# Transformer layer: rotary windowed attention plus top-2 mixture of eight experts

A Trainium2 kernel in Tile, and a series of changes to it. Each change is traced through the code, then its result is given.

Sixteen units of 512 tokens are normalized by `norm`, transposed into `xnT` and gated, while `run` walks 32 sequences in four sub-turns each, computing row maxima in `high`, exponentials in `less`, and weighted sums in `values`. A generator `beside` is advanced once per `turn`; it finishes the start-up, steps the remaining norms within a budget `room`, routes tokens in `NG` groups, scatters rows to DRAM, and then emits the expert blocks and the final adds. TensorE fills PSUM tiles of `ps_m`, `ps_s` and `ps_y`, ScalarE and VectorE drain them, GpSimd does side work queued through `att.then`, and the queues move rows. Under `manual_schedule` each engine takes its instructions in the order of the code, and a tile whose tag has no free slot waits until every access to the earlier holder is done.

## The inputs

The reference program's inputs, by name, type and shape:

~~~text
L0_attn_x: float32 [32, 256, 128]
L0_attn_Wqkv: float32 [384, 128]
L0_attn_Wproj: float32 [128, 128]
L0_attn_bproj: float32 [128]
L0_ffn_gate_w: float32 [8, 128]
L0_ffn_gate_b: float32 [8]
L0_ffn_w1: float32 [8, 128, 512]
L0_ffn_b1: float32 [8, 512]
L0_ffn_w2: float32 [8, 512, 128]
L0_ffn_b2: float32 [8, 128]
~~~

## The kernel

This version passes the check below. Parts that the changes do not touch are left out, as marked.

~~~python
import math
from contextlib import ExitStack
import numpy as np
import concourse.bass as bass
import concourse.tile as tile
from concourse import mybir
from concourse.masks import make_identity
from concourse._compat import with_exitstack
F32 = mybir.dt.float32
I32 = mybir.dt.int32
BF16 = mybir.dt.bfloat16
AF = mybir.ActivationFunctionType
ALU = mybir.AluOpType
AX = mybir.AxisListType
PSUM = bass.MemoryType.PSUM
P = 128
NH = 16
HD = 8
WIN = 64
T = 256
NE = 8
EPS = 1e-5
ROPE_BASE = 10000.0
NEG = -1.0e30
TB = 512
NT = TB // P
BT = 256
NF, NHB, NHU = 57, 21, 14
NB = NF + NHB
HT = BT // 2
ER = 8192 + HT
NI = NHB - NHU
NG = 2
HB = 64
NR = HB + 12
C_COS = 0
C_SIN = 256
C_HEAD = 512
C_MQ = 516
C_MK = 772
C_PICK = 964
C_PRE = 1220
C_TIE = 1348
C_NUM = 1356
C_BASE = 1364
NQ = 8192 // P // NG + 1
C_RUN = C_BASE + NE
C_BLK = C_RUN + NQ * NE
C_AT = C_BLK + NB
C_ROW = C_AT + NB
C_VOID = C_ROW + 128
C_ALL = C_VOID + 15
ROW = 130
def constants():
    f = np.float32
    c = np.zeros((P, C_ALL), f)
    p = np.arange(P)
    e = np.arange(NE)
    c[:, C_PRE : C_PRE + P] = p[:, None] < p[None, :]
    c[:, C_TIE : C_TIE + NE] = NE - e
    c[:, C_HEAD : C_HEAD + 4] = (p % 4)[:, None] == np.arange(4)[None, :]
    c[:, C_NUM : C_NUM + NE] = e
    n = np.arange(NB)
    c[:, C_BLK : C_BLK + NB] = np.where(n < NF, n, n - NF)
    c[:, C_AT : C_AT + NB] = np.where(n < NF, BT * n, HT * (n - NF - NHU) + NE * ER)
    c[:, C_ROW : C_ROW + 128] = p[:, None] + P * np.arange(128)[None, :]
    c[:, C_BASE : C_BASE + NE] = ER * e
    c[:, C_RUN : C_RUN + NQ * NE] = np.arange(NQ * NE) % NQ > 0
    c[:, C_VOID : C_VOID + 15] = 2 * 8192 + HT * np.arange(15)[None, :] + p[:, None]
    r = (p % HB)[:, None]
    k = np.arange(2 * HB)[None, :]
    ok = (k >= r) & (k <= r + WIN)
    c[:, C_MQ : C_MQ + 2 * HB] = np.where(ok & (k >= HB), f(0), f(NEG))
    c[:, C_MQ + 2 * HB : C_MQ + 4 * HB] = np.where(ok, f(0), f(NEG))
    q = np.arange(HB)[None, :]
    c[:, C_MK : C_MK + HB] = np.where(q >= r, f(0), f(NEG))
    c[:, C_MK + HB : C_MK + 2 * HB] = np.where(q <= r, f(0), f(NEG))
    c[:, C_MK + 2 * HB : C_MK + 3 * HB] = NEG
    for i in range(4):
        at = C_PICK + HB * i
        c[:HB, at : at + HB] = np.eye(HB, dtype=f)
        c[HB + 3 * i : HB + 3 * i + 3, at : at + HB] = 1
    half = HD // 2
    inv = f(1.0) / f(ROPE_BASE) ** (np.arange(half, dtype=f) / f(half))
    freq = np.arange(T, dtype=f)[None, :] * inv[p % 32 // 8][:, None]
    c[:, C_COS : C_COS + T] = np.cos(freq)
    c[:, C_SIN : C_SIN + T] = np.sin(freq) * np.where(p % 8 < 4, f(-1), f(1))[:, None]
    return c, np.zeros((P, 2 * P), f)
@with_exitstack
def tile_layer(
    ctx: ExitStack,
    tc: tile.TileContext,
    x: bass.AP,
# ... lines 94 to 105 left out
):
    nc = tc.nc
    B, _, D = x.shape
    H = w1.shape[2]
    NHC = H // P
    NU = B * T // TB
    NN = NU * NT
    GN = NN // NG
    WROW = H + NHC * D + D
    xf = x.rearrange("b t d -> (b t) d")
    of = out.rearrange("b t d -> (b t) d")
    keep = ctx.enter_context(tc.tile_pool(name="keep", bufs=1))
    def kept(name, shape, dtype=F32):
        return keep.tile(shape, dtype, tag=name, name=name)
    EN = mybir.EngineType
    ctx.enter_context(
        tc.manual_schedule(engines={EN.PE, EN.DVE, EN.Activation, EN.SP, EN.Pool})
    )
    pools = ExitStack()
    def pool(name, bufs, **kw):
        return pools.enter_context(tc.tile_pool(name=name, bufs=bufs, **kw))
    fixed, work = pool("fixed", 1), pool("work", 2)
    ps_m, ps_s = pool("ps_m", 3, space=PSUM), pool("ps_s", 1, space=PSUM)
    ps_y = pool("ps_y", 1, space=PSUM)
    early = ExitStack()
    xnp = early.enter_context(tc.tile_pool(name="xnp", bufs=1))
    small = early.enter_context(tc.tile_pool(name="small", bufs=2))
    xns = [xnp.tile([P, NT, ROW], F32, tag=f"xn{u}", name=f"xn{u}") for u in range(NU)]
    raw = ExitStack()
    rawp = raw.enter_context(tc.tile_pool(name="raw", bufs=1))
    ident = kept("ident", [P, P])
    make_identity(nc, ident)
    c = kept("c", [P, C_ALL])
    wqkv_n = rawp.tile([P, 3, D], F32, tag="wqkv_n", name="wqkv_n")
    gw_n = rawp.tile([NE, D], F32, tag="gw_n", name="gw_n")
    wproj_n = rawp.tile([P, D], F32, tag="wproj_n", name="wproj_n")
    gb = kept("gb", [P, NE])
    b1_n = kept("b1_n", [NE, H])
    b2_n = rawp.tile([NE, D], F32, tag="b2_n", name="b2_n")
    bp_n = rawp.tile([NE, D], F32, tag="bp_n", name="bp_n")
# ... lines 146 to 148 left out
    nc.scalar.dma_start(out=b2_n, in_=b2)
    xs = [kept(f"x{u}", [P, NT, D]) for u in range(NU)]
    def load_x(u, tiles=slice(0, NT)):
        at = u * TB
        nc.sync.dma_start(
            out=xs[u][:, tiles, :],
            in_=xf[at + tiles.start * P : at + tiles.stop * P, :].rearrange(
                "(n p) d -> p n d", p=P
            ),
        )
    load_x(0, slice(0, 2))
    nc.sync.dma_start(out=wqkv_n, in_=wqkv.rearrange("(t p) c -> p t c", p=P))
    nc.sync.dma_start(out=c[:, 0:C_MQ], in_=cst[:, 0:C_MQ])
    load_x(0, slice(2, 4))
    nc.sync.dma_start(out=c[:, C_MQ:C_PICK], in_=cst[:, C_MQ:C_PICK])
    load_x(1)
    nc.sync.dma_start(out=c[:, C_PICK:C_ALL], in_=cst[:, C_PICK:C_ALL])
    nc.sync.dma_start(out=wproj_n, in_=wproj)
    load_x(2)
    def loads_late():
        for u in range(3, NU):
            yield False
            load_x(u)
            if u == 3:
                nc.sync.dma_start(out=b1_n, in_=b1)
    xs_d = tc.dram_tile([NE * ER + NI * HT, ROW], F32, name="xs_d")
    ys_d = tc.dram_tile([2 * B * T + (NE + NI) * HT, D], F32, name="ys_d")
    w_d = tc.dram_tile([NE, P, WROW], F32, name="w_d")
    b2_d = tc.dram_tile([NE, D], F32, name="b2_d")
    cos = c[:, C_COS : C_COS + T].unsqueeze(1).to_broadcast([P, 2, T])
    sin = c[:, C_SIN : C_SIN + T].unsqueeze(1).to_broadcast([P, 2, T])
    wT = kept("wT", [P, 3, D])
    gwT = kept("gwT", [P, NE])
    wpT = kept("wpT", [P, D])
    nhalf = kept("nhalf", [P, NT])
    w_all = kept("w_all", [P, NN, NE])
    goes = kept("goes", [P, 2, NN, 2], I32)
# ... lines 186 to 189 left out
    b1_b = kept("b1_b", [P, NHC, NB])
    ones = kept("ones", [P, P])
    xnT = [kept(f"xnT{u}", [P, TB]) for u in range(NU)]
    def weights(misc):
        pw = misc("pw")
        for t in range(3):
            nc.tensor.transpose(pw[:, t * D : (t + 1) * D], wqkv_n[:, t, :], ident)
        for t in (1, 0):
            natural = pw[:, t * D : (t + 1) * D].rearrange(
                "p (i s d) -> p i d s", i=4, s=4
            )
            nc.vector.tensor_copy(
                wT[:, t, :].rearrange("p (i d s) -> p i d s", i=4, d=HD), natural
            )
        nc.vector.tensor_copy(wT[:, 2, :], pw[:, 2 * D : 3 * D])
    def weights_gates(misc):
        pw2 = misc("pw2")
        nc.tensor.matmul(pw2[:, 0:NE], lhsT=gw_n, rhs=ident[0:NE, 0:NE], start=True, stop=True)
        nc.vector.tensor_copy(gwT, pw2[:, 0:NE])
    def weights_late(misc):
        pw3 = misc("pw3")
        nc.tensor.transpose(pw3[:, 0:D], wproj_n, ident)
        nc.vector.tensor_copy(wpT, pw3[:, 0:D])
        nc.vector.tensor_add(b2_n, b2_n, bp_n)
        nc.sync.dma_start(out=b2_d[:, :], in_=b2_n)
    mq = kept("mq", [P, 2, 2 * HB], BF16)
    unit = kept("unit", [P, P], BF16)
    unit2 = kept("unit2", [P, HB], BF16)
    pick_i = kept("pick_i", [NR, 4, HB], BF16)
    own, nxt, non = (slice(C_MK + HB * n, C_MK + HB * (n + 1)) for n in range(3))
    def masks():
        nc.vector.tensor_copy(
            mq, c[:, C_MQ : C_MQ + 4 * HB].rearrange("p (n k) -> p n k", n=2)
        )
        nc.vector.tensor_copy(unit2[0:HB, :], ident[0:HB, 0:HB])
        nc.vector.tensor_copy(unit2[HB:P, :], ident[HB:P, HB:P])
    def masks_late():
        nc.vector.tensor_copy(unit, ident)
        nc.vector.tensor_copy(
            pick_i, c[0:NR, C_PICK : C_PICK + 4 * HB].rearrange("p (i k) -> p i k", i=4)
        )
    def norm(u, lo=0, hi=NT):
        tiles, nt, name = slice(lo, hi), hi - lo, f"{u}_{lo}"
        st = small.tile([P, NT, 6], F32, tag="st", name=f"st{name}")
        mv = small.tile([P, NT, 2], F32, tag="mv", name=f"mv{name}")
        for n in range(nt):
            if n % 2 == 0:
                yield True
            nc.vector.bn_stats(st[:, n, :], xs[u][:, lo + n, :])
            nc.vector.bn_aggr(mv[:, n, :], st[:, n, :])
        ve = small.tile([P, NT], F32, tag="ve", name=f"ve{name}")
        nc.vector.tensor_scalar_add(ve[:, 0:nt], mv[:, 0:nt, 1], EPS)
        rstd = small.tile([P, NT], F32, tag="rstd", name=f"rstd{name}")
        att.then(
            lambda: nc.gpsimd.tensor_tensor(rstd[:, 0:nt], ve[:, 0:nt], nhalf[:, 0:nt], ALU.pow)
        )
        yield False
        off = small.tile([P, NT], F32, tag="off", name=f"off{name}")
        nc.vector.scalar_tensor_tensor(
            off[:, 0:nt], mv[:, 0:nt, 0], -1.0, rstd[:, 0:nt], ALU.mult, ALU.mult
        )
        xn = xns[u]
        for n in range(nt):
            if n == 2 and u > 1:
                yield False
            nc.scalar.activation(
                xn[:, lo + n, 0:D], xs[u][:, lo + n, :], AF.Identity,
                bias=off[:, n : n + 1], scale=rstd[:, n : n + 1],
            )
        yield False
        pt = misc(f"pt{name}")
        for n in range(nt):
            nc.tensor.transpose(pt[:, n * P : (n + 1) * P], xn[:, lo + n, 0:D], ident)
        nc.scalar.copy(xnT[u][:, lo * P : hi * P], pt[:, 0 : nt * P])
        yield False
        pg = misc(f"pg{name}")
        for n in range(nt):
            nc.tensor.matmul(
                pg[:, n * NE : (n + 1) * NE], lhsT=xnT[u][:, (lo + n) * P : (lo + n + 1) * P],
                rhs=gwT, start=True, stop=True,
            )
        nc.vector.tensor_add(
            w_all[:, u * NT + lo : u * NT + hi, :],
            pg[:, 0 : nt * NE].rearrange("p (n e) -> p n e", e=NE),
            gb.unsqueeze(1).to_broadcast([P, nt, NE]),
        )
    def route(g, rt, misc):
        tiles = slice(g * GN, (g + 1) * GN)
        def temp(name, shape, dtype=F32):
            return rt.tile(shape, dtype, tag=name, name=f"{name}_{g}")
        def wide(a):
            return a.unsqueeze(2).to_broadcast([P, GN, NE])
# ... lines 282 to 338 left out
    def blocks(rt, misc):
        yield False
        def temp(name, shape, dtype=F32):
            return rt.tile(shape, dtype, tag=name, name=name)
        after, base = run[:, :, GN], c[:, C_BASE : C_BASE + NE]
        def steps_of(name, more, size):
            n_i = temp(f"{name}_i", [P, NE], I32)
            nc.vector.scalar_tensor_tensor(n_i, after, float(more), base, ALU.add, ALU.subtract)
            nc.vector.tensor_single_scalar(
                n_i, n_i, size.bit_length() - 1, ALU.arith_shift_right
            )
            n = temp(name, [P, NE])
            nc.vector.tensor_copy(n, n_i)
            return n
# ... lines 353 to 355 left out
        def bounds(n, count):
            nc.vector.tensor_tensor_scan(
                f[:, n + 1, :], ones[:, 0:NE], count, 0.0, ALU.mult, ALU.add
            )
            nc.vector.tensor_sub(f[:, n, :], f[:, n + 1, :], count)
# ... lines 361 to 418 left out
    def numbers(u, k):
        nc.gpsimd.tensor_copy(
            xns[u][:, :, D:].bitcast(I32), goes[:, k, u * NT : (u + 1) * NT, :]
        )
    def spread_tile(n, k):
        spread.append(
            nc.gpsimd.indirect_dma_start(
                out=xs_d,
                out_offset=bass.IndirectOffsetOnAxis(ap=slot[:, n, k : k + 1], axis=0),
                in_=xns[n // NT][:, n % NT, :],
                in_offset=None,
            )
        )
    def apart(transfers, name):
        transfers = [t.ins for t in transfers]
        for t in transfers:
            tc.add_to_no_dep_group(name, t)
        for t in transfers:
            tc.declare_no_dep(t, group=name, reason="rows of their own")
    class Attention:
# ... lines 439 to 450 left out
        def then(self, work):
            self.later.append(work)
        def flush(self):
            for work in self.later:
                work()
            self.later.clear()
        def clear(self, n):
            fixed = self.fixed
            def put(a, value):
                if n == 0:
                    nc.gpsimd.memset(a, value)
                else:
                    some = ident[:, 0:1].to_broadcast(a.shape)
                    nc.scalar.activation(a, some, AF.Identity, bias=value, scale=0.0)
            vst = fixed.tile([P, 3, 4, 2, 32], F32, tag=f"vst{n}", name=f"vst{n}")
            put(vst.rearrange("p n i o k -> p (n i o k)"), 1.0)
            self.vsts.append(vst)
            if n > 0:
                km = fixed.tile([P, 4, HB + T], F32, tag=f"km{n}", name=f"km{n}")
                put(km.rearrange("p s t -> p (s t)"), 0.0)
                self.kms.append(km)
            qm = fixed.tile([P, 4, T], F32, tag=f"qm{n}", name=f"qm{n}")
            put(qm.rearrange("p s t -> p (s t)"), 0.0)
            self.qms.append(qm)
        def masks(self, n):
            yield False
            fixed = self.fixed
            pair = []
            self.rss.append(pair)
            for o, kinds in enumerate(((own, nxt, own, nxt), (non, own, nxt, own))):
                rs = fixed.tile([NR, 4, T], BF16, tag=f"rs{n}{o}", name=f"rs{n}{o}")
                for j, kind in enumerate(kinds):
                    nc.scalar.copy(
                        rs[0:HB, :, j * HB : (j + 1) * HB],
                        c[0:HB, kind].unsqueeze(1).to_broadcast([HB, 4, HB]),
                    )
                pair.append(rs)
                yield False
        def misc(self, name, dtype=F32):
            return self.ps_m.tile(
                [P, 2048 // mybir.dt.size(dtype)], dtype, tag="misc", name=name
            )
        def project(self, u, t, halves=slice(0, 2), alone=False):
            name = f"{'qk'[t]}{u}_{halves.start}"
            a = self.misc(f"p{name}")
            to = slice(halves.start * T, halves.stop * T)
            nc.tensor.matmul(a[:, to], lhsT=wT[:, t, :], rhs=xnT[u][:, to], start=True, stop=True)
            if (u, t) not in self.half:
                self.half[u, t] = [
                    self.work.tile(
                        [P, 2, T], F32, tag=("qT", "kT")[t], name=f"r{name}", bufs=2 + t
                    ),
                    self.work.tile([P, 2, T], F32, tag="rot", name=f"rot{name}"),
                ]
            ra, rb = (x[:, halves, :] for x in self.half[u, t])
            nc.vector.stream_shuffle(
                rb.rearrange("p b t -> p (b t)"), a[:, to], [n ^ 4 for n in range(32)]
            )
            if alone:
                nc.vector.tensor_mul(rb, rb, sin[:, halves, :])
            else:
                self.then(lambda: nc.gpsimd.tensor_mul(rb, rb, sin[:, halves, :]))
            nc.vector.tensor_mul(
                ra, a[:, to].rearrange("p (b t) -> p b t", t=T), cos[:, halves, :]
            )
        def sum(self, u, t, halves=slice(0, 2)):
            ra, rb = self.half[u, t]
            nc.vector.tensor_add(ra[:, halves, :], ra[:, halves, :], rb[:, halves, :])
            self.qk[u, t] = ra
        def alone(self, z, t, queues=(nc.sync,)):
            a = self.qk[z // 2, t][:, z % 2, :]
            to = (self.qms, self.kms)[t][z % 3]
            at = HB * t
            for s in range(4):
                queues[s % len(queues)].dma_start(
                    out=to[s::4, s, at : at + T], in_=a[s::4, :]
                )
        def alone_first(self):
            a = self.qk[0, 1][:, 0, :]
            for s in range(4):
                nc.scalar.activation(
                    self.kms[0][:, s, HB:], a, AF.Identity,
                    scale=c[:, C_HEAD + s : C_HEAD + s + 1],
                )
        def warm(self, n):
            self.warmed.append(n)
            ps = self.misc(f"warm{len(self.warmed)}")
            some = ident.bitcast(BF16)
            for k in range(n):
                nc.tensor.matmul(
                    ps, lhsT=some[:, 0:P], rhs=some[:, 0:P].unsqueeze(1).to_broadcast([P, 4, P]),
                    start=True, stop=True, skip_group_check=True,
                )
        def v(self, z):
            u, t0 = z // 2, z % 2 * T
            pv = self.misc(f"pv{z}")
            for n in range(2):
                nc.tensor.matmul(
# ... lines 549 to 551 left out
                )
            for rows, tiles, frm in (
                (slice(0, P), slice(0, 2), slice(0, 2)),
                (slice(0, HB), slice(2, 3), slice(1, 2)),
                (slice(HB, P), slice(2, 3), slice(0, 1)),
            ):
                flat = self.vsts[z % 3][rows, tiles].rearrange("p n i o k -> p (n i o k)")
                step = flat.ap[-1][0]
                n = tiles.stop - tiles.start
# ... lines 561 to 569 left out
        def high(self, z, m, ip):
            q, km = self.qk[z // 2, 0][:, z % 2, :], self.kms[z % 3]
            ps = self.ps_s.tile([P, 2, 4, P], F32, tag="sh", name=f"sh{z}_{m}{ip}")
            def masks():
                for ii in range(2):
                    half = slice(HB * ii, HB * ii + HB)
                    for h in range(2):
                        which = 0 if m == 0 and h == 0 else 1
                        nc.tensor.matmul(
                            ps[HB * h : HB * h + HB, ii, :, :],
                            lhsT=unit2[half, :],
                            rhs=mq[half, which, :].unsqueeze(1).to_broadcast([HB, 4, 2 * HB]),
                            start=True, stop=False, skip_group_check=True,
                        )
            def scores():
                for h in range(2):
                    t = 2 * m + h
                    for ii in range(2):
                        r = slice(32 * (2 * ip + ii), 32 * (2 * ip + ii) + 32)
                        nc.tensor.matmul(
                            ps[HB * h : HB * h + HB, ii, :, :],
                            lhsT=q[r, t * HB : (t + 1) * HB],
                            rhs=km[r, :, t * HB : (t + 2) * HB],
                            start=False, stop=True, skip_group_check=True,
                        )
                        yield
            def drain():
                if (m, ip) == (0, 0):
                    self.seqs[z] = dict(
                        mx=self.work.tile([P, 2, 4, 4], F32, tag="mx", name=f"mx{z}")
                    )
                mx = self.seqs[z]["mx"][:, m, 2 * ip : 2 * ip + 2, :]
                nc.vector.tensor_reduce(mx, ps, AX.X, ALU.max, negate=True)
                self.past.append(mx[0:1, 0, 0:1])
            return masks, scores, drain
        def parts(self, z):
            mx = self.seqs[z]["mx"]
            pc = self.work.tile([P, 2, 4, 4, 3], BF16, tag="pc", name=f"pc{z}")
            at = [pc[:, :, :, :, n].rearrange("p m s i -> p m i s") for n in range(3)]
            rest = self.work.tile([P, 2, 4, 4], F32, tag="rest", name=f"rest{z}")
# ... lines 610 to 614 left out
            self.past.append(pc[0:1, 0, 0, 0, 2:3])
        def parts_rows(self, z, both=False):
            pc = self.seqs[z]["pc"]
            pm = self.misc(f"pm{z}", BF16)
            for s in range(4):
                for m in range(2):
                    nc.tensor.transpose(
                        pm[HB:NR, s * T + m * P : s * T + m * P + P],
                        pc[:, m, s, :, :].rearrange("p i n -> p (i n)"), unit,
                    )
            for n, rs in enumerate(self.rss[z % 2]):
                (nc.vector.tensor_copy if both and n else nc.scalar.copy)(
                    rs[HB:NR, :, :], pm[HB:NR, :].rearrange("p (s t) -> p s t", s=4)
                )
        def less(self, z, n, ip, tag="sl"):
            k, qm, rs = self.qk[z // 2, 1][:, z % 2, :], self.qms[z % 3], self.rss[z % 2]
            ps = self.ps_s.tile([P, 2, 4, P], F32, tag=tag, name=f"sl{z}_{n}{ip}")
            def masks():
                for ii in range(2):
                    for e in range(2):
                        nc.tensor.matmul(
                            ps[HB * e : HB * e + HB, ii, :, :],
                            lhsT=pick_i[:, 2 * ip + ii, :],
                            rhs=rs[e][:, :, n * P : (n + 1) * P],
                            start=True, stop=False, skip_group_check=True,
                        )
            def scores():
                does = ((0, 0, 0, P), (1, 1, HB, P)) if n == 0 else (
                    (0, 2, 0, P), (1, 1, 0, HB), (1, 3, HB, P))
                for e, kt, lo, hi in does:
                    for ii in range(2):
                        r = slice(32 * (2 * ip + ii), 32 * (2 * ip + ii) + 32)
                        nc.tensor.matmul(
                            ps[HB * e : HB * e + HB, ii, :, lo:hi],
                            lhsT=k[r, kt * HB : (kt + 1) * HB],
                            rhs=qm[r, :, n * P + lo : n * P + hi],
                            start=False, stop=True, skip_group_check=True,
                        )
                        yield
            def drain():
                pr = self.work.tile([P, 2, 4, P], F32, tag="pr", name=f"pr{z}_{n}{ip}", bufs=3)
                nc.scalar.activation(pr, ps, AF.Exp, scale=1.0 / math.sqrt(HD))
                self.seqs[z]["pr", n, ip] = pr
            return masks, scores, drain
        def values(self, z, n):
            q = self.seqs[z]
            py = self.ps_y.tile([P, 4, P], F32, tag="y", name=f"y{z}_{n}")
            for tile_, lo, hi in ((0, 0, P),) if n == 0 else ((2, 0, HB), (1, HB, P)):
                for o in range(2):
                    for i in range(4):
                        nc.tensor.matmul(
                            py[32 * i : 32 * i + 32, 2 * o : 2 * o + 2, lo:hi],
                            lhsT=self.vsts[z % 3][:, tile_, i, o, :],
                            rhs=q["pr", n, i // 2][:, i % 2, 2 * o : 2 * o + 2, lo:hi],
                            start=True, stop=True, skip_group_check=True,
                        )
            if n == 0:
                q["yt"] = self.work.tile([P, 4, 8, 32], F32, tag="yt", name=f"yt{z}", bufs=1)
            nc.vector.transpose(
                q["yt"][:, :, 4 * n : 4 * n + 4, :].rearrange("p s n k -> p s (n k)"), py
            )
            if n == 0:
                self.past.append(q["yt"][0:1, 0, 0, 0:1])
        def divide(self, z):
            flat = self.seqs[z]["yt"].rearrange("p s n k -> p (s n k)")
            step = flat.ap[-1][0]
            def view(at, ap):
                return bass.AP(
                    tensor=flat.tensor, offset=flat.offset + at * step,
                    ap=[flat.ap[0]] + [[x * step, y] for x, y in ap],
                )
            rc = self.work.tile([P, 4, 8], F32, tag="rc", name=f"rc{z}")
            nc.vector.reciprocal(rc, view(30, [(248, 4), (32, 8)]))
            yn = self.work.tile([P, 8, 4, HD], F32, tag="yn", name=f"yn{z}", bufs=1)
            nc.vector.tensor_mul(
                yn.rearrange("p n s d -> p s n d"),
                view(0, [(264, 4), (32, 8), (1, HD)]),
                rc.unsqueeze(3).to_broadcast([P, 4, 8, HD]),
            )
            yT = self.work.tile([P, T], F32, tag="yT", name=f"yT{z}")
            nc.vector.transpose(yT, yn.rearrange("p n s d -> p (n s d)"))
            self.seqs[z]["yT"] = yT
            self.past.append(yT[0:1, 0:1])
        def end(self, z):
            u, b, yT = z // 2, z % 2, self.seqs.pop(z)["yT"]
            po = self.misc(f"pj{z}")
            for n in range(2):
                nc.tensor.matmul(
                    po[:, n * D : (n + 1) * D], lhsT=yT[:, n * P : (n + 1) * P], rhs=wpT,
                    start=True, stop=True,
                )
            xb = xs[u][:, 2 * b : 2 * b + 2, :]
            nc.vector.tensor_add(xb, po[:, 0 : 2 * D].rearrange("p (n d) -> p n d", d=D), xb)
            self.past.append(xb[0:1, 0, 0:1])
            self.ended.add(z)
            if u in self.added:
                self.out(z)
        def out(self, z):
            u, b = z // 2, z % 2
            nc.sync.dma_start(
                out=of[z * T : (z + 1) * T, :].rearrange("(n p) d -> p n d", p=P),
                in_=xs[u][:, 2 * b : 2 * b + 2, :],
            )
        def run(self, beside):
            us = self.us
            first, stop = 2 * us[0], 2 * us[-1] + 2
            def live(y):
                return first <= y < stop
            def together(*works):
                works = [w for w in works if w is not None]
                for w in works:
                    w[0]()
                going = [w[1]() for w in works]
                while going:
                    going = [g for g in going if next(g, going) is not going]
                for w in reversed(works):
                    w[2]()
            def turn(z, r):
                self.now = z, r
                next(beside, None)
                self.flush()
                self.past.clear()
            for z in range(first, stop):
                for r in range(4):
                    lz, ln = (z - 2, 1) if r < 2 else (z - 1, 0)
                    together(
                        self.less(lz, ln, 1 - r % 2) if live(lz) else None,
                        self.high(z, r // 2, r % 2),
                    )
                    if z < first + 3:
                        self.warm(4 if z == first else 3 if (z, r) < (first + 1, 2) else 2)
                    u = z // 2 + 1
                    more = u in us
                    if r == (z == 1) and z % 2 and more:
                        self.sum(u, 1)
                    if r == 0:
                        if live(z - 2):
                            self.values(z - 2, 0)
                        if live(z - 1):
                            self.parts_rows(z - 1)
                    if z == 1 and r == 0:
                        self.project(u, 1)
                    if r == 1 and z and more:
                        self.project(u, 1 - z % 2)
                    if r == 1 and live(z + 1):
                        self.alone(z + 1, 1)
                    if r == 2:
                        if live(z - 2):
                            self.values(z - 2, 1)
                            self.divide(z - 2)
                        self.alone(z, 0)
                    if r == 3:
                        if z % 2 and more:
                            self.sum(u, 0)
                        self.parts(z)
                        self.v(z)
                        if live(z - 2):
                            self.end(z - 2)
                    turn(z, r)
            def single(z, n, ip):
                masks, scores, drain = self.less(z, n, ip, "sl" if ip else "sh")
                masks()
                for _ in scores():
                    pass
                drain()
            y, z = stop - 2, stop - 1
            single(y, 1, 1)
            self.parts_rows(z, True)
            single(y, 1, 0)
            self.values(y, 0)
            turn(stop, 0)
            single(z, 0, 1)
            single(z, 0, 0)
            self.values(y, 1)
            self.divide(y)
            turn(stop, 1)
            single(z, 1, 1)
            self.end(y)
            single(z, 1, 0)
            self.values(z, 0)
            turn(stop, 2)
            self.values(z, 1)
            self.divide(z)
            self.end(z)
            for _ in beside:
                pass
    att = Attention(list(range(NU)), (work, ps_m, ps_y, ps_s, fixed))
    misc = att.misc
    nc.gpsimd.memset(nhalf, -0.5)
    att.kms.append(fixed.tile([P, 4, HB + T], F32, tag="km0", name="km0"))
    nc.gpsimd.memset(att.kms[0][:, :, 0:HB], 0.0)
    att.clear(0)
    nc.gpsimd.memset(ones, 1.0)
    first = [norm(0, 2 * h, 2 * h + 2) for h in range(2)]
    sides = [slice(h, h + 1) for h in range(2)]
    att.warm(11)
    for _ in range(2):
        next(first[0])
    att.flush()
    next(first[0])
    weights(misc)
    att.warm(3)
    next(first[0])
    for _ in range(2):
        next(first[1])
    att.flush()
    masks()
    next(first[1])
    att.project(0, 1, sides[0], alone=True)
    att.sum(0, 1, sides[0])
    att.alone_first()
    att.project(0, 0, sides[0], alone=True)
    att.sum(0, 0, sides[0])
    att.warm(6)
    second = norm(1)
    def opening():
        next(first[1])
        att.project(0, 1, sides[1], alone=True)
        att.sum(0, 1, sides[1])
        att.clear(1)
        yield
        att.project(0, 0, sides[1])
        for _ in range(3):
            next(second)
        yield
        att.sum(0, 0, sides[1])
        next(second)
        weights_gates(misc)
        masks_late()
        for _ in att.masks(0):
            pass
        yield
        next(second)
        weights_late(misc)
        for g in first:
            for _ in g:
                pass
        att.clear(2)
        nc.gpsimd.tensor_copy(
            goes[:, :, :, 0], c[:, C_ROW : C_ROW + 2 * NN].rearrange("p (k n) -> p k n", k=2)
        )
        raw.close()
        yield
    def experts():
        with (
            tc.tile_pool(name="wt", bufs=5) as wt,
            tc.tile_pool(name="hid", bufs=2) as hid,
            tc.tile_pool(name="io", bufs=2) as io,
        ):
            def load(b):
                e = nc.sync.value_load(exps[0:1, 0, b : b + 1], min_val=0, max_val=NE - 1)
                n = 2 if b < NF else 1
                end = NE * ER - HT if b < NF else NE * ER + NI * HT
                r = nc.sync.value_load(
                    exps[0:1, 1, b : b + 1], min_val=0, max_val=end - n * P
                )
                x = wt.tile([P, 2, ROW], F32, tag="xg", name=f"xg{b}")[:, 0:n]
                nc.sync.dma_start(
                    out=x, in_=xs_d[bass.ds(r, n * P), :].rearrange("(p n) d -> p n d", n=n)
                )
                w = wt.tile([P, WROW], F32, tag="w", name=f"w{b}")
                nc.sync.dma_start(
                    out=w, in_=w_d[bass.ds(e, 1), :, :].rearrange("o p d -> (o p) d")
                )
                return x, w
            def turn(b, x):
                n = x.shape[1]
                pt = misc(f"pxg{b}")[:, 0 : n * P]
                for j in range(n):
                    nc.tensor.transpose(pt[:, j * P : (j + 1) * P], x[:, j, 0:D], ident)
                xT = io.tile([P, BT], F32, tag="xT", name=f"xgT{b}")[:, 0 : n * P]
                nc.vector.tensor_copy(xT, pt)
                at = io.tile([P, 2, 2], I32, tag="at", name=f"at{b}", bufs=4)[:, 0:n]
                nc.vector.tensor_copy(at, x[:, :, D:].bitcast(I32))
                return xT, at
            def up(b, xT, w):
                t = xT.shape[1]
                h = hid.tile([P, NHC, BT], F32, tag="h", name=f"h{b}")[:, :, 0:t]
                for k, tag in ((0, "sh"), (2, "sl")):
                    ph = ps_s.tile([P, 2, 4, P], F32, tag=tag, name=f"ph{b}_{k}").rearrange(
# ... lines 895 to 908 left out
            def down(b, h, w, at):
                m = at.shape[1]
                z = w[:, H : H + NHC * D].rearrange("p (k d) -> p k d", d=D)
                po = ps_y.tile([P, 4, P], F32, tag="y", name=f"po{b}").rearrange(
# ... lines 913 to 920 left out
                y = io.tile([P, 2, D], F32, tag="y", name=f"yg{b}", bufs=4)[:, 0:m]
# ... lines 922 to 938 left out
            for b in range(NF):
                order.append(b)
                while (n + 1) * NF <= (b + 1) * NHB:
                    order.append(NF + n)
                    n += 1
            assert sorted(order) == list(range(NB))
            ahead = [load(b) for b in order[:4]]
            yield
            yield
            (xT, at), last = turn(order[0], ahead[0][0]), None
            for n, b in enumerate(order):
                x, w = ahead.pop(0)
                now, to = xT, at
                if n + 1 < NB:
                    xT, at = turn(order[n + 1], ahead[0][0])
                h = up(b, now, w)
                if last is not None:
                    down(*last)
                if n + 4 < NB:
                    ahead.append(load(order[n + 4]))
                last = (b, h, w, to)
            down(*last)
    def collect():
        for k in range(2):
            for u in range(NU):
                yield
                at = k * B * T + u * TB
                nc.gpsimd.dma_start(
                    out=xs[u], in_=ys_d[at : at + TB, :].rearrange("(n p) d -> p n d", p=P),
                    accum_op=ALU.add,
                )
                if k:
                    att.added.add(u)
                    for z in (2 * u, 2 * u + 1):
                        if z in att.ended:
                            att.out(z)
    def beside():
        yield from opening()
        rt = early.enter_context(tc.tile_pool(name="rt", bufs=1))
        void = rt.tile([P, NE, ROW], F32, tag="void", name="void")
        nc.gpsimd.memset(void, 0.0)
        def fill(first, n):
            at = C_VOID + first
            nc.gpsimd.tensor_copy(void[:, 0:n, D].bitcast(I32), c[:, at : at + n])
        def pack():
            for e in range(NE):
                yield False
                nc.sync.dma_start(out=w_d[e, :, 0:H], in_=w1[e])
                nc.sync.dma_start(
                    out=w_d[e, :, H : H + NHC * D].rearrange("p (k d) -> p k d", d=D),
                    in_=w2[e].rearrange("(k p) d -> p k d", p=P),
                )
                yield False
                nc.sync.dma_start(
                    out=w_d[e, :, H + NHC * D :], in_=b2_d[e : e + 1, :].to_broadcast([P, D])
                )
        def fills():
            yield False
            fill(0, NE)
            for e in range(NE):
# ... lines 999 to 1009 left out
        def scatters():
            for g in range(NG):
                while g not in slots:
                    yield
                for n in range(2 * GN):
# ... lines 1015 to 1019 left out
                    if n % 2:
                        yield
        going = [["norm1", second, False]]
        finished = {"norm0"}
        def begin(name, steps, urgent=False):
            entry = [name, steps, next(steps)]
            going.insert(0, entry) if urgent else going.append(entry)
        def go_on(entry):
            entry[2] = next(entry[1], None)
            if entry[2] is None:
                finished.add(entry[0])
                going.remove(entry)
        rows = NE * ER
        fill(NE, NI)
        spread.append(
            nc.sync.dma_start(
                out=xs_d[rows : rows + NI * HT, :].rearrange("(j p) d -> p j d", p=P),
                in_=void[:, 0:NI],
            )
        )
        transfers = scatters()
        u, g, last = 2, 0, False
        while next(transfers, transfers) is not transfers:
            z, r = att.now
            if (z, r) == (1, 0):
                begin("loads", loads_late())
            if (z, r) == (1, 1):
                begin("masks1", att.masks(1))
            if (z, r) == (3, 0):
                begin("pack", pack())
            room = ((2, 2, 0, 0) if z == 0 else (1, 1, 0, 1) if z % 2 else (2, 1, 0, 1))[r]
            light = [e for e in going if e[2] is False]
            for entry in light:
                go_on(entry)
            while room > 0:
                due = [e for e in going if e[2] is True and e not in light]
                if due:
                    go_on(due[0])
                elif u < NU:
                    begin(f"norm{u}", norm(u))
                    u += 1
                    continue
                else:
                    break
                room -= 1
            if g < NG and all(f"norm{n}" in finished for n in range(NU // NG * (g + 1))):
                begin(f"route{g}", route(g, rt, misc), urgent=True)
                g += 1
            slots.extend(n for n in range(NG) if f"route{n}" in finished and n not in slots)
            if len(slots) == NG and not last:
                begin("blocks", blocks(rt, misc))
                last = True
            if "blocks" in finished and "fills" not in [e[0] for e in going] + list(finished):
                begin("fills", fills())
            yield
        assert not going, going
        apart(spread, "spread")
        early.close()
        yield from experts()
        apart(returned, "returned")
        yield from collect()
    att.run(beside())
    pools.close()
_INS = [
    "L0_attn_x", "L0_attn_Wqkv", "L0_attn_Wproj", "L0_attn_bproj", "L0_ffn_gate_w",
    "L0_ffn_gate_b", "L0_ffn_w1", "L0_ffn_b1", "L0_ffn_w2", "L0_ffn_b2",
]
_OUTS = [((32, 256, 128), "float32")]
def kernel(**inputs):
    import concourse.bacc as _bacc
    import concourse.tile as _tile
    from concourse.bass_utils import run_bass_kernel_spmd as _run
    nc = _bacc.Bacc("TRN2", target_bir_lowering=False, num_devices=1)
    arrays, args = {}, []
    given = {name: np.ascontiguousarray(inputs[name]) for name in _INS}
    given["const_cols"], given["const_experts"] = constants()
    for name, a in given.items():
        arrays[f"in_{name}_dram"] = a
        args.append(
            nc.dram_tensor(
# ... lines 1100 to 1102 left out
    for i, (shape, dtype) in enumerate(_OUTS):
        dt = mybir.dt.from_np(np.dtype(dtype))
        args.append(nc.dram_tensor(f"out_{i}_dram", shape, dt, kind="ExternalOutput").ap())
    with _tile.TileContext(nc) as tc:
# ... lines 1107 to 1110 left out
~~~

## The check

Each version is built for the chip and then run in the instruction-level simulator with its race detector on. The run must end, and the outputs must be finite and agree with the reference within bounds. A version can fail by a data race (a PSUM bank conflict among them), a semaphore race, a deadlock, NaN or inf, wrong values, a read of memory that it has not written, or a refusal by the build. The simulator fills memory that was never written with NaN and refuses most reads of bytes that still belong to an earlier tile. Tile gives a tile its slot at its first write; tiles of one tag take their slots in the order in which the code first writes them, while other ready work may be reordered; a deadlock over slots is found when the kernel is built.

## Change 1, to the kernel above

~~~diff
--- before.py
+++ after.py
@@ -838,18 +838,18 @@
             next(second)
         yield
         att.sum(0, 0, sides[1])
-        next(second)
         weights_gates(misc)
+        for _ in range(2):
+            next(second)
+        for g in first:
+            for _ in g:
+                pass
+        yield
         masks_late()
         for _ in att.masks(0):
             pass
-        yield
-        next(second)
+        att.clear(2)
         weights_late(misc)
-        for g in first:
-            for _ in g:
-                pass
-        att.clear(2)
         nc.gpsimd.tensor_copy(
             goes[:, :, :, 0], c[:, C_ROW : C_ROW + 2 * NN].rearrange("p (k n) -> p k n", k=2)
         )
~~~

The change reorders `opening`, taking two steps of `second` and the rest of `first` right after `weights_gates` and moving `masks_late` and `att.masks(0)` into the last step, with `att.clear(2)` ahead of `weights_late` there. Two things are to be checked: whether `gwT` and the `rstd` of `norm(1)` are written before the advanced steps read them, and whether `unit`, `pick_i` and `rss[0]` are written before `parts_rows(0)` and the first `less` use them.

`weights_gates` now stands ahead of the first users of `gwT`: the fifth step of each `first` generator, whose `pg` matmuls take `rhs=gwT`, follows it in the same segment. The `rstd` of `norm(1)` is queued by the third `next(second)`, in the segment before, and `turn(0, 1)` calls `self.flush()` after that segment yields, so the `pow` is emitted there. The two steps in the next segment are the fourth, which reads `rstd` for `off` and `xn`, and the fifth, which transposes that `xn` into `xnT[1]`. The project of unit 1 comes at `z == 1, r == 0`, two turns on.

`masks_late`, `att.masks(0)` and `att.clear(2)` run in the last segment, inside `turn(0, 3)`. `parts_rows(0)` is called at `z = 1, r = 0`, and the first live `less` is `less(0, 0, 1)` at `z = 1, r = 2`, so `unit`, `pick_i` and `rss[0]` are written ahead of both. `kms[2]` is first wanted by `alone(2, 1)` at `z = 1, r = 1`, and `weights_late` still reads `wproj_n` before `raw.close()`.

Verdict: it passes the check.

Result: the version passed the check.

## Change 2, to the kernel above

~~~diff
--- before.py
+++ after.py
@@ -815,25 +815,24 @@
     weights(misc)
     att.warm(3)
     next(first[0])
-    for _ in range(2):
-        next(first[1])
-    att.flush()
+    next(first[1])
+    att.warm(2)
     masks()
-    next(first[1])
+    att.clear(0)
     att.project(0, 1, sides[0], alone=True)
     att.sum(0, 1, sides[0])
+    next(first[1])
     att.alone_first()
     att.project(0, 0, sides[0], alone=True)
     att.sum(0, 0, sides[0])
-    att.warm(6)
+    att.project(0, 1, sides[1])
+    att.flush()
     second = norm(1)
     def opening():
-        next(first[1])
-        att.project(0, 1, sides[1], alone=True)
         att.sum(0, 1, sides[1])
+        att.project(0, 0, sides[1])
         att.clear(1)
-        yield
-        att.project(0, 0, sides[1])
+        nc.gpsimd.memset(ones, 1.0)
         for _ in range(3):
             next(second)
         yield
~~~

The change rearranges the start-up, advancing `first[1]` in fewer steps, projecting the second half of the keys earlier, adding an `att.clear(0)` call and removing one yield from `opening`. Two things are to be checked: whether the second half of `xnT[0]` is written before `project(0, 1, sides[1])` reads it, and whether `vsts`, `qms` and their slots in `fixed` still serve each `z % 3` after both `att.clear(0)` calls.

`norm(0, 2, 4)` reaches `nc.scalar.copy(xnT[u][:, lo * P : hi * P], ...)` on its fourth `next`: nothing, statistics, `off` with `xn`, then the transposes. Only two calls of `next(first[1])` stand before `att.project(0, 1, sides[1])`, whose matmul reads columns 256 to 511 of `xnT[0]`; the rest come in `for g in first`, inside `opening`. Those columns are read unwritten. That is a fault of the run, and the build settles slots before any run.

The two `att.clear(0)` calls write two tiles of tag `vst0`, and `fixed` has one slot per tag. `append` makes them `vsts[0]` and `vsts[1]`. The first is read by `values` for z = 0, 3, up to 30, so its slot is held until `values(30, 1)`. The second tile's `memset` waits for that slot. `values(1, 0)` reads `vsts[1]` and waits for the `memset`. Under `manual_schedule` TensorE takes its instructions in the order of the code, so `values(30, 1)` waits behind `values(1, 0)`. The circle is closed.

Verdict: it deadlocks.

Result: the version deadlocked.

~~~text
DeadlockException: Deadlock detected!
Tile vst0_238 (needed by I-239, InstMemset from kernel.py::461) is waiting for a slot of tag 'vst0' (without tag= or offset=, a tile's tag is its name) of pool 'fixed' (bufs=1); all of that tag's slots are held by vst0_184.
Tile sh0_10_359 (needed by I-360, InstMatmult from kernel.py::578) is waiting for a slot of tag 'sh' of pool 'ps_s' (bufs=1); all of that tag's slots are held by sh0_01_318.
If the tiles on a line above must be live at the same time, raise bufs= for their tag or give some of them another tag.
  line 1105, in kernel: with _tile.TileContext(nc) as tc:
~~~

## Change 3, to the kernel above

~~~diff
--- before.py
+++ after.py
@@ -30,7 +30,7 @@
 HT = BT // 2
 ER = 8192 + HT
 NI = NHB - NHU
-NG = 2
+NG = 4
 HB = 64
 NR = HB + 12
 C_COS = 0
@@ -43,9 +43,8 @@
 C_TIE = 1348
 C_NUM = 1356
 C_BASE = 1364
-NQ = 8192 // P // NG + 1
 C_RUN = C_BASE + NE
-C_BLK = C_RUN + NQ * NE
+C_BLK = C_RUN + 17 * NE
 C_AT = C_BLK + NB
 C_ROW = C_AT + NB
 C_VOID = C_ROW + 128
@@ -65,7 +64,7 @@
     c[:, C_AT : C_AT + NB] = np.where(n < NF, BT * n, HT * (n - NF - NHU) + NE * ER)
     c[:, C_ROW : C_ROW + 128] = p[:, None] + P * np.arange(128)[None, :]
     c[:, C_BASE : C_BASE + NE] = ER * e
-    c[:, C_RUN : C_RUN + NQ * NE] = np.arange(NQ * NE) % NQ > 0
+    c[:, C_RUN : C_RUN + 17 * NE] = np.arange(17 * NE) % 17 > 0
     c[:, C_VOID : C_VOID + 15] = 2 * 8192 + HT * np.arange(15)[None, :] + p[:, None]
     r = (p % HB)[:, None]
     k = np.arange(2 * HB)[None, :]
@@ -129,7 +128,7 @@
     ps_y = pool("ps_y", 1, space=PSUM)
     early = ExitStack()
     xnp = early.enter_context(tc.tile_pool(name="xnp", bufs=1))
-    small = early.enter_context(tc.tile_pool(name="small", bufs=2))
+    small = early.enter_context(tc.tile_pool(name="small", bufs=4))
     xns = [xnp.tile([P, NT, ROW], F32, tag=f"xn{u}", name=f"xn{u}") for u in range(NU)]
     raw = ExitStack()
     rawp = raw.enter_context(tc.tile_pool(name="raw", bufs=1))
@@ -230,15 +229,33 @@
         )
     def norm(u, lo=0, hi=NT):
         tiles, nt, name = slice(lo, hi), hi - lo, f"{u}_{lo}"
-        st = small.tile([P, NT, 6], F32, tag="st", name=f"st{name}")
         mv = small.tile([P, NT, 2], F32, tag="mv", name=f"mv{name}")
-        for n in range(nt):
-            if n % 2 == 0:
-                yield True
-            nc.vector.bn_stats(st[:, n, :], xs[u][:, lo + n, :])
-            nc.vector.bn_aggr(mv[:, n, :], st[:, n, :])
         ve = small.tile([P, NT], F32, tag="ve", name=f"ve{name}")
-        nc.vector.tensor_scalar_add(ve[:, 0:nt], mv[:, 0:nt, 1], EPS)
+        if u < 2:
+            st = small.tile([P, NT, 6], F32, tag="st", name=f"st{name}")
+            for n in range(nt):
+                if n % 2 == 0:
+                    yield True
+                nc.vector.bn_stats(st[:, n, :], xs[u][:, lo + n, :])
+                nc.vector.bn_aggr(mv[:, n, :], st[:, n, :])
+            nc.vector.tensor_scalar_add(ve[:, 0:nt], mv[:, 0:nt, 1], EPS)
+        else:
+            xn = xns[u]
+            for n in range(nt):
+                if n % 2 == 0:
+                    yield True
+                nc.scalar.activation(
+                    xn[:, n, 0:D], xs[u][:, n, :], AF.Identity, accum_out=mv[:, n, 0:1]
+                )
+            nc.vector.tensor_scalar_mul(mv[:, :, 0], mv[:, :, 0], -1.0 / D)
+            for n in range(nt):
+                if n % 2 == 0:
+                    yield False
+                nc.scalar.activation(
+                    xn[:, n, 0:D], xs[u][:, n, :], AF.Square, bias=mv[:, n, 0:1],
+                    accum_out=mv[:, n, 1:2],
+                )
+            nc.vector.tensor_scalar(ve, mv[:, :, 1], 1.0 / D, EPS, ALU.mult, ALU.add)
         rstd = small.tile([P, NT], F32, tag="rstd", name=f"rstd{name}")
         att.then(
             lambda: nc.gpsimd.tensor_tensor(rstd[:, 0:nt], ve[:, 0:nt], nhalf[:, 0:nt], ALU.pow)
@@ -246,12 +263,10 @@
         yield False
         off = small.tile([P, NT], F32, tag="off", name=f"off{name}")
         nc.vector.scalar_tensor_tensor(
-            off[:, 0:nt], mv[:, 0:nt, 0], -1.0, rstd[:, 0:nt], ALU.mult, ALU.mult
+            off[:, 0:nt], mv[:, 0:nt, 0], -1.0 if u < 2 else 1.0, rstd[:, 0:nt], ALU.mult, ALU.mult
         )
         xn = xns[u]
         for n in range(nt):
-            if n == 2 and u > 1:
-                yield False
             nc.scalar.activation(
                 xn[:, lo + n, 0:D], xs[u][:, lo + n, :], AF.Identity,
                 bias=off[:, n : n + 1], scale=rstd[:, n : n + 1],
~~~

The change routes in four groups, gives `small` four buffers, and for `u >= 2` computes the normalization statistics with ScalarE accumulations instead of `bn_stats`. Two things are to be checked: whether `mv` and `ve` hold the negated mean and the variance plus `EPS` that `off` and `rstd` need on that branch, and whether `C_RUN` and the temporaries of `rt` fit four `route` groups of `GN` tiles.

For `u >= 2` the first pass sums `x` into `mv[:, n, 0:1]`; the Trainium skill (ScalarE activation tables) says that the accumulator output adds along the free dimension. Times `-1.0 / D` this is the negated mean. `AF.Square` with it as bias sums squared deviations, `ve` is their mean plus `EPS`, and the factor 1.0 keeps the sign. This place holds. `GN` is 16, so 17 is `GN + 1`, and no temporary of `route` is wanted before `norm2` is finished, which is later than what follows.

What decides is the number of steps. `norm(2)` now copies into `xnT[2]` on its seventh `next`. At turn (1, 0) `begin` takes the first and the `room` of 1 the second; turn (1, 1) takes the third. As a `False` entry it then gets one per turn: (1, 2), (1, 3), (2, 0), and the seventh at (2, 1). But `run` calls `self.project(u, 1 - z % 2)` with `u = 2` at `z = 2, r = 1`, ahead of `turn(2, 1)`. Its matmul reads `xnT[2]` before anything has written it.

Verdict: it reads memory that it has not written, or goes out of bounds.

Result: the version read memory that it had not written, or went out of bounds.

~~~text
RuntimeError: Attempt to read data for sbuf tensor xnT2_162 (id: 61) accessed memory that's uninitialized
~~~

## Change 4, to the kernel above

~~~diff
--- before.py
+++ after.py
@@ -30,7 +30,7 @@
 HT = BT // 2
 ER = 8192 + HT
 NI = NHB - NHU
-NG = 2
+NG = 4
 HB = 64
 NR = HB + 12
 C_COS = 0
@@ -43,9 +43,8 @@
 C_TIE = 1348
 C_NUM = 1356
 C_BASE = 1364
-NQ = 8192 // P // NG + 1
 C_RUN = C_BASE + NE
-C_BLK = C_RUN + NQ * NE
+C_BLK = C_RUN + 17 * NE
 C_AT = C_BLK + NB
 C_ROW = C_AT + NB
 C_VOID = C_ROW + 128
@@ -65,7 +64,7 @@
     c[:, C_AT : C_AT + NB] = np.where(n < NF, BT * n, HT * (n - NF - NHU) + NE * ER)
     c[:, C_ROW : C_ROW + 128] = p[:, None] + P * np.arange(128)[None, :]
     c[:, C_BASE : C_BASE + NE] = ER * e
-    c[:, C_RUN : C_RUN + NQ * NE] = np.arange(NQ * NE) % NQ > 0
+    c[:, C_RUN : C_RUN + 17 * NE] = np.arange(17 * NE) % 17 > 0
     c[:, C_VOID : C_VOID + 15] = 2 * 8192 + HT * np.arange(15)[None, :] + p[:, None]
     r = (p % HB)[:, None]
     k = np.arange(2 * HB)[None, :]
@@ -129,7 +128,7 @@
     ps_y = pool("ps_y", 1, space=PSUM)
     early = ExitStack()
     xnp = early.enter_context(tc.tile_pool(name="xnp", bufs=1))
-    small = early.enter_context(tc.tile_pool(name="small", bufs=2))
+    small = early.enter_context(tc.tile_pool(name="small", bufs=4))
     xns = [xnp.tile([P, NT, ROW], F32, tag=f"xn{u}", name=f"xn{u}") for u in range(NU)]
     raw = ExitStack()
     rawp = raw.enter_context(tc.tile_pool(name="raw", bufs=1))
@@ -230,15 +229,33 @@
         )
     def norm(u, lo=0, hi=NT):
         tiles, nt, name = slice(lo, hi), hi - lo, f"{u}_{lo}"
-        st = small.tile([P, NT, 6], F32, tag="st", name=f"st{name}")
         mv = small.tile([P, NT, 2], F32, tag="mv", name=f"mv{name}")
-        for n in range(nt):
-            if n % 2 == 0:
-                yield True
-            nc.vector.bn_stats(st[:, n, :], xs[u][:, lo + n, :])
-            nc.vector.bn_aggr(mv[:, n, :], st[:, n, :])
         ve = small.tile([P, NT], F32, tag="ve", name=f"ve{name}")
-        nc.vector.tensor_scalar_add(ve[:, 0:nt], mv[:, 0:nt, 1], EPS)
+        if u < 4:
+            st = small.tile([P, NT, 6], F32, tag="st", name=f"st{name}")
+            for n in range(nt):
+                if n % 2 == 0:
+                    yield True
+                nc.vector.bn_stats(st[:, n, :], xs[u][:, lo + n, :])
+                nc.vector.bn_aggr(mv[:, n, :], st[:, n, :])
+            nc.vector.tensor_scalar_add(ve[:, 0:nt], mv[:, 0:nt, 1], EPS)
+        else:
+            xn = xns[u]
+            for n in range(nt):
+                if n % 2 == 0:
+                    yield True
+                nc.scalar.activation(
+                    xn[:, n, 0:D], xs[u][:, n, :], AF.Identity, accum_out=mv[:, n, 0:1]
+                )
+            nc.vector.tensor_scalar_mul(mv[:, :, 0], mv[:, :, 0], -1.0 / D)
+            for n in range(nt):
+                if n % 2 == 0:
+                    yield False
+                nc.scalar.activation(
+                    xn[:, n, 0:D], xs[u][:, n, :], AF.Square, bias=mv[:, n, 0:1],
+                    accum_out=mv[:, n, 1:2],
+                )
+            nc.vector.tensor_scalar(ve, mv[:, :, 1], 1.0 / D, EPS, ALU.mult, ALU.add)
         rstd = small.tile([P, NT], F32, tag="rstd", name=f"rstd{name}")
         att.then(
             lambda: nc.gpsimd.tensor_tensor(rstd[:, 0:nt], ve[:, 0:nt], nhalf[:, 0:nt], ALU.pow)
@@ -246,12 +263,10 @@
         yield False
         off = small.tile([P, NT], F32, tag="off", name=f"off{name}")
         nc.vector.scalar_tensor_tensor(
-            off[:, 0:nt], mv[:, 0:nt, 0], -1.0, rstd[:, 0:nt], ALU.mult, ALU.mult
+            off[:, 0:nt], mv[:, 0:nt, 0], -1.0 if u < 2 else 1.0, rstd[:, 0:nt], ALU.mult, ALU.mult
         )
         xn = xns[u]
         for n in range(nt):
-            if n == 2 and u > 1:
-                yield False
             nc.scalar.activation(
                 xn[:, lo + n, 0:D], xs[u][:, lo + n, :], AF.Identity,
                 bias=off[:, n : n + 1], scale=rstd[:, n : n + 1],
~~~

The change routes in four groups, gives `small` four buffers, moves the statistics to ScalarE accumulations for `u >= 4`, and selects the factor in `off` by `u < 2`. Two things are to be checked: whether the slots of `small` are released in time for the interleaved `norm` steps, and whether the factor in `off` suits the sign of the mean held in `mv` for every `u`.

For `u >= 4`, `mv` is first written on a norm's second `next` and last read, by `off`, on its sixth. A new norm begins only when no entry is due, so one norm at a time spends `room`; after the third call each gets one call per turn. Between a third and a sixth call the budget `(2, 1, 0, 1)` / `(1, 1, 0, 1)` yields 3 units at most: both paid steps of the next norm and one of the norm after. Three `mv` tiles are then live against four slots. The `bn_stats` branch reads `mv` for `off` by the fourth call, a shorter span. The slots suffice.

The branch is chosen by `u < 4`, the factor by `u < 2`. For units 0 and 1 `mv` holds the mean and the factor is -1.0; from unit 4 on it holds the negated mean and the factor is 1.0. Units 2 and 3 take `bn_aggr`, so `mv` holds the plain mean, yet the factor is 1.0. Their `xn` is `(x + mean) * rstd`, which enters attention, gate and experts: batches 4 to 7 come out finite and wrong.

Verdict: it gives wrong values.

Result: the version gave wrong values.

~~~text
output 0 (32, 256, 128): relative error 9.722e-02 (under 2e-2 is asked for); farthest at (5, 34, 2): 2.2505221366882324 for -0.7925635576248169
~~~
